# A change to a kernel

A Trainium2 kernel in raw Bass. Each change is traced through the code before it is run; then its result is given, and at the end why.

## The inputs

From the reference program:

~~~python
kernel_name = 'mk_conv_preact_d4_conv_nchw32_f53d75'
~~~

The reference program's inputs, by name, type and shape:

~~~text
x: float32 [8, 32, 256, 256]
L0_conv_w1: float32 [32, 32, 3, 3]
L0_conv_b1: float32 [32]
L0_conv_g1: float32 [32]
L0_conv_beta1: float32 [32]
L0_conv_w2: float32 [32, 32, 3, 3]
L0_conv_b2: float32 [32]
L0_conv_g2: float32 [32]
L0_conv_beta2: float32 [32]
L1_conv_t_grid: float32 [1, 256]
L1_conv_x_grid: float32 [1, 256]
L1_conv_wp1r: float32 [32, 32, 4]
L1_conv_wp1i: float32 [32, 32, 4]
L1_conv_wp2r: float32 [32, 32, 4]
L1_conv_wp2i: float32 [32, 32, 4]
L1_conv_wrr: float32 [32, 32, 4, 4]
L1_conv_wri: float32 [32, 32, 4, 4]
L2_conv_pn_g: float32 [32]
L2_conv_pn_b: float32 [32]
L2_conv_k1_ln_g: float32 [16]
L2_conv_k1_ln_b: float32 [16]
L2_conv_k1_ws: float32 [16, 128]
L2_conv_k1_wb: float32 [16, 16]
L2_conv_k1_bb: float32 [16]
L2_conv_k2_ln_g: float32 [16]
L2_conv_k2_ln_b: float32 [16]
L2_conv_k2_ws: float32 [16, 128]
L2_conv_k2_wb: float32 [16, 16]
L2_conv_k2_bb: float32 [16]
L2_conv_k3_ln_g: float32 [32]
L2_conv_k3_ln_b: float32 [32]
L2_conv_k3_ws: float32 [32, 256]
L2_conv_k3_wb: float32 [32, 32]
L2_conv_k3_bb: float32 [32]
L2_conv_k4_ln_g: float32 [32]
L2_conv_k4_ln_b: float32 [32]
L2_conv_k4_ws: float32 [32, 256]
L2_conv_k4_wb: float32 [32, 32]
L2_conv_k4_bb: float32 [32]
~~~

## The kernel

This version passes the check below. Parts that the changes do not touch are left out, as marked.

~~~python
from contextlib import ExitStack
import numpy as np
import concourse.bass as bass
from concourse import mybir
F32 = mybir.dt.float32
F32R = mybir.dt.float32r
I32 = mybir.dt.int32
ALU = mybir.AluOpType
ACT = mybir.ActivationFunctionType
P = 128
QUAD = 32
IMAGES, CH, ROWS, COLS = 8, 32, 256, 256
GROUP = P // CH
HALVES = IMAGES // GROUP
BAND = 8
BANDS = ROWS // BAND
TILE = BAND * COLS
BANK = 512
# ... lines 19 to 27 left out
def pipeline(eng, count, stages):
    deep = max(lag for lag, _ in stages)
    for t in range(deep + 1):
        for lag, step in stages:
            if t >= lag:
                step(t - lag)
    with eng.Fori(deep + 1, count) as t:
        for lag, step in stages:
            step(t - lag)
    for t in range(count, count + deep):
        for lag, step in stages:
            if t - lag < count:
                step(t - lag)
def pipeline_by_two(eng, count, stages):
    deep = max(lag for lag, _ in stages)
    first = deep + 2 - deep % 2
    def round_(number, parity):
        for lag, step in stages:
# ... lines 46 to 54 left out
def wait_past(eng, sem, value):
    if not isinstance(value, int) or value > 0:
        eng.wait_ge(sem, value)
def wait_both(eng, sem_a, value_a, sem_b, value_b):
    value_a, value_b = (v if isinstance(v, int) else eng.to_reg(v) for v in (value_a, value_b))
    wait_past(eng, sem_a, value_a)
    wait_past(eng, sem_b, value_b)
# ... lines 62 to 69 left out
        last = dve.scalar_tensor_tensor(y, t, 1.5, y, ALU.add, ALU.mult)
# ... lines 71 to 87 left out
    last = dve.scalar_tensor_tensor(y, q, RSQRT[0], y, ALU.add, ALU.mult)
# ... lines 89 to 94 left out
class Net:
# ... lines 96 to 98 left out
    def sb(self, ctx, name, shape, dt=F32):
        self.count += 1
        return ctx.enter_context(self.nc.sbuf_tensor(f"{name}_{self.count}", shape, dt))
    def ps(self, ctx, name, shape):
        self.count += 1
        return ctx.enter_context(self.nc.psum_tensor(f"{name}_{self.count}", shape, F32))
    def sem(self, ctx, name):
        self.count += 1
        if ctx not in self.sems:
            self.sems[ctx] = []
            ctx.callback(self.clear, ctx)
        self.sems[ctx].append(self.nc.alloc_semaphore(f"{name}_{self.count}"))
        return self.sems[ctx][-1]
# ... lines 112 to 114 left out
    def scratch(self, name):
        return self.nc.dram_tensor(name, [BANDS, HALVES, P, TILE], F32).ap()
def load_constants(net, ctx, names):
    nc, ins = net.nc, net.ins
    selections = [n for n in names if n.startswith("c_sel")]
    own = {n: net.sb(ctx, n, list(ins[n].shape), F32R if n in selections else F32) for n in names}
    net.c.update({n.removeprefix("c_"): tile for n, tile in own.items()})
    with ExitStack() as local:
        staged = {n: net.sb(local, "staged", list(ins[n].shape)) for n in selections}
        loaded = net.sem(local, "loaded")
# ... lines 125 to 135 left out
def norm_vectors(net, stats, average, eps, scale, bias, gamma=None, beta=None):
    nc = net.nc
    n = stats.shape[1]
    with ExitStack() as local:
# ... lines 140 to 146 left out
        loaded, own, gmean, sp_ready, gvar = (net.sem(local, k) for k in ("loaded", "own", "gmean", "spread", "gvar"))
# ... lines 148 to 189 left out
def input_stats(net, x_rows, stats):
    nc = net.nc
    span = 2
    with ExitStack() as local:
        xt = net.sb(local, "xt", [P, HALVES, span * TILE])
        part = net.sb(local, "part", [P, HALVES, span * TILE // BANK * 6])
        loaded = [net.sem(local, f"loaded{h}") for h in range(HALVES)]
# ... lines 197 to 201 left out
        def _(sp):
            def load(t):
                for h in range(HALVES):
                    wait_past(sp, used[h], t)
                    sp.dma_start(xt[:, h, :], wide[P * h:P * h + P, t, :]).then_inc(loaded[h], 16)
# ... lines 207 to 236 left out
def conv_layer(net, source, scale, bias, weights, conv_bias, target, stats, first):
# ... lines 238 to 241 left out
    with ExitStack() as local:
        def sb(name, shape, dt=F32):
            return net.sb(local, name, shape, dt)
# ... lines 245 to 254 left out
        part = sb("part", [P, HALVES, CHUNKS2 * 6])
# ... lines 256 to 261 left out
        def sem(name):
            return net.sem(local, name)
        uc_loaded, measured = ([sem(f"{k}{h}") for h in range(2)] for k in ("uc_loaded", "measured"))
        loaded, stored = ([[sem(f"{k}{parity}{h}") for h in range(2)] for parity in range(2)] for k in ("loaded", "stored"))
# ... lines 266 to 282 left out
        def _(sp):
# ... lines 284 to 286 left out
            def load(r, parity):
                for h in range(HALVES):
                    wait_both(sp, normed, 2 * (r - 2) + h + 1, squared, 2 * (r - 2) + h + 1)
                    if first:
                        rows = source[P * h:P * h + P, :].rearrange("p (r w) -> p r w", w=COLS)
                        bands = source[P * h:P * h + P, :].rearrange("p (t n) -> p t n", n=TILE)
                        main = bands[:, r, :]
                        above = rows[:, (r * BAND + ROWS - 1) % ROWS, :]
                        below = rows[:, (r * BAND + BAND) % ROWS, :]
                    else:
                        main = source[r, h]
                        above = source[(r + BANDS - 1) % BANDS, h, :, (BAND - 1) * COLS:]
                        below = source[(r + 1) % BANDS, h, :, 0:COLS]
                    sp.dma_start(xt[:, parity, h, 1:BAND + 1, :].rearrange("p r w -> p (r w)"), main).then_inc(loaded[parity][h], 16)
                    sp.dma_start(xt[:, parity, h, 0, :], above).then_inc(loaded[parity][h], 16)
                    sp.dma_start(xt[:, parity, h, BAND + 1, :], below).then_inc(loaded[parity][h], 16)
# ... lines 303 to 311 left out
            def store(r, parity, h):
                sp.wait_ge(taken_out, 2 * r + h + 1)
                sp.dma_start(target[r, h], v_sb[:, parity, h, :]).then_inc(stored[parity][h], 16)
# ... lines 315 to 389 left out
        def _(pe):
# ... lines 391 to 441 left out
            def convolve(r, h, groups):
                pe.wait_ge(uc_loaded[h], (r + 1) * 256)
                for k in groups:
                    p, o = k // 2, k % 2
                    wait_past(pe, evacuated, (2 * r + h) * 4 + k - 1)
                    for d in range(3):
                        for b in range(GROUP):
                            last = m.matmul(conv[QUAD * b:QUAD * b + QUAD, k % 2, :], w_sb[:, o, d, :],
                                            uc[:, h, b, 2 * p:2 * p + 2, d:d + COLS], start=(d == 0), stop=(d == 2),
                                            tile_position=(0, QUAD * b))
# ... lines 452 to 487 left out
        def _(dve):
# ... lines 489 to 547 left out
            def take_u(r, slot):
# ... lines 549 to 553 left out
                elif slot == 1:
# ... lines 555 to 558 left out
                    product_u(1, 2, 4, slice(0, 4), 1).then_inc(taken_u, 1)
                else:
                    product_u(1, 6, 4, slice(0, 4), 0).then_inc(taken_u, 1)
# ... lines 562 to 565 left out
            def measure(r, parity, h, chunks):
# ... lines 567 to 569 left out
                if chunks[-1] == CHUNKS2 - 1:
                    last.then_inc(measured[h], 1)
# ... lines 572 to 597 left out
def residual_layer(net, x_rows, source, scale, bias, target, stats):
    nc, c = net.nc, net.c
    CHUNKS = TILE // BANK
    with ExitStack() as local:
        def sb(name, shape, dt=F32):
            return net.sb(local, name, shape, dt)
# ... lines 604 to 607 left out
        part = sb("part", [P, HALVES, CHUNKS * 6])
# ... lines 609 to 611 left out
        def sem(name):
            return net.sem(local, name)
        x_loaded, stored = ([sem(f"{k}{h}") for h in range(2)] for k in ("x_loaded", "stored"))
        loaded = [[sem(f"loaded{parity}{h}") for h in range(2)] for parity in range(2)]
        rectified, squared, summed, read, norms, tanhs, factors, spread_ready, o_ready, added, half_ready, x1_ready, measured = (
            sem(k) for k in ("rectified", "squared", "summed", "read", "norms", "tanhs", "factors", "spread_ready",
                             "o_ready", "added", "half_ready", "x1_ready", "measured"))
        block = local.enter_context(nc.Block())
        def quad(n):
            return slice(QUAD * n, QUAD * n + QUAD)
# ... lines 622 to 624 left out
        def two_bands(eng, band, ahead=0):
# ... lines 626 to 635 left out
        def _(sp):
            def load(r, parity):
                for h in range(HALVES):
                    wait_past(sp, squared, 2 * (r - 2) + h + 1)
                    sp.dma_start(tt[:, parity, h, :], source[r, h]).then_inc(loaded[parity][h], 16)
# ... lines 641 to 645 left out
            def store(r, _):
                for h in range(HALVES):
                    wait_both(sp, x1_ready, 2 * r + h + 1, half_ready, 2 * r + h + 1)
                    sp.dma_start(target[r, h], x1[:, h, :]).then_inc(stored[h], 16)
            pipeline_by_two(sp, BANDS, [(0, load), (2, store), (1, load_x)])
            for h in range(HALVES):
                sp.wait_ge(stored[h], 16 * BANDS)
        @block.scalar
        def _(act):
            a = nc.scalar
            def squares(r, parity, h):
                act.wait_ge(loaded[parity][h], 8 * (r - parity) + 16)
                wait_past(act, o_ready, 2 * (r - 2) + h + 1)
                t, rectified_t = tt[:, parity, h, :], r_sb[:, parity, h, :]
                a.activation(rectified_t, t, ACT.Relu, bias=bias, scale=scale).then_inc(rectified, 1)
                wait_past(act, summed, 2 * (r - 1) + h + 1)
# ... lines 662 to 667 left out
            def evacuate(r, h):
                wait_past(act, stored[h], 16 * r)
                wait_past(act, measured, 2 * (r - 1) + h + 1)
# ... lines 671 to 684 left out
        def _(pe):
            mm = nc.tensor
            def sum_squares(r, h):
# ... lines 688 to 696 left out
                last.then_inc(summed, 1)
            def spread_factors(r, h):
                pe.wait_ge(factors, r + 1)
                wait_past(pe, o_ready, 2 * r + h)
# ... lines 701 to 705 left out
            def add(r, h):
                pe.wait_ge(x_loaded[h], 16 * r + 16)
                wait_past(pe, x1_ready, 2 * r + h)
                for n in range(2):
                    mm.matmul(total[:, n, :], c["ident"][:], xt[:, h, cols(2 + n)], start=True, stop=False)
                pe.wait_ge(o_ready, 2 * r + h + 1)
                for n in range(2):
                    last = mm.matmul(total[:, n, :], c["ident"][:], o_sb[:, h, cols(2 + n)], start=False, stop=True)
                last.then_inc(added, 1)
# ... lines 715 to 728 left out
        def _(dve):
            v = nc.vector
            def product(r, parity, h):
                wait_past(dve, added, 2 * (r - 1) + h + 1)
                dve.wait_ge(spread_ready, 2 * r + h + 1)
                v.tensor_tensor(o_sb[:, h, :], r_sb[:, parity, h, :], spread[:].rearrange("p n w -> p (n w)"), ALU.mult).then_inc(o_ready, 1)
            def add(r, h):
                dve.wait_ge(x_loaded[h], 16 * r + 16)
                wait_past(dve, stored[h], 16 * r)
                dve.wait_ge(o_ready, 2 * r + h + 1)
                v.tensor_tensor(x1[:, h, ON_DVE], o_sb[:, h, ON_DVE], xt[:, h, ON_DVE], ALU.add).then_inc(half_ready, 1)
            def norm(r):
                dve.wait_ge(summed, 2 * r + 2)
# ... lines 742 to 760 left out
            def measure(r, h):
# ... lines 762 to 766 left out
                last.then_inc(measured, 1)
# ... lines 768 to 782 left out
MODES = 4
KP = CH * MODES
SUB = ROWS // 2
def spread_table(net, vectors, table):
    nc = net.nc
    with ExitStack() as local:
        wide = net.sb(local, "wide", [P, HALVES, P])
        rows = net.ps(local, "rows", [P, HALVES, P])
        ready, done = net.sem(local, "wide_ready"), net.sem(local, "rows_ready")
# ... lines 792 to 803 left out
def pole_kernels(net, g1, g2):
    nc, ins = net.nc, net.ins
    N = CH * KP
    with ExitStack() as local:
# ... lines 808 to 813 left out
        consts, inverse, transformed, kept = (net.sem(local, k) for k in ("consts", "inverse", "transformed", "kept"))
        poles = [net.sem(local, f"poles{n}") for n in range(2)]
        block = local.enter_context(nc.Block())
        CHUNKS = N // BANK
        PER = BANK // KP
        @block.sync
        def _(sp):
            sp.dma_start(dft[:], ins["c_dft"]).then_inc(consts, 16)
            sp.dma_start(freq[:], ins["c_freq"]).then_inc(consts, 16)
            for n, name in enumerate(("x_grid", "t_grid")):
                sp.dma_start(grid[:, n, :], ins[name][:, 0:3].to_broadcast([P, 3])).then_inc(consts, 16)
# ... lines 825 to 828 left out
        def _(dve):
            v = nc.vector
            dve.wait_ge(consts, 64)
# ... lines 832 to 867 left out
        def _(act):
            a = nc.scalar
            for n in range(2):
                for k in range(CHUNKS):
                    act.wait_ge(transformed, n * CHUNKS + k + 1)
                    i = slice(PER * k, PER * k + PER)
                    real, imag = (acc[:, k % 2, z, :].rearrange("p (i m) -> p i m", m=KP) for z in range(2))
                    if n == 0:
                        a.copy(g1[:, i, 0, :], real)
                        a.copy(g1[:, i, 1, :], imag).then_inc(kept, 1)
                    else:
                        a.mul(g2[:, i, 0, :], imag, -1.0)
                        a.copy(g2[:, i, 1, :], real)
                        a.copy(g2[:, i, 2, :], imag).then_inc(kept, 1)
def residues(net, source, scale_table, bias_table, g1, g2, coef):
    nc, ins = net.nc, net.ins
    with ExitStack() as local:
        rows = net.sb(local, "rows", [P, 2, IMAGES, COLS])
        xs = net.sb(local, "xs", [P, IMAGES, SUB])
        t_sb = net.sb(local, "t_sb", [P, 2, IMAGES, 2, KP])
        res = net.sb(local, "res", [P, CH, 2, MODES])
        prod = net.sb(local, "prod", [P, 4, 2, 2, 2, KP])
        acc = net.sb(local, "acc", [P, 4, 2, 2, 2, KP])
        mask = net.sb(local, "mask", [P, KP])
        t_ps = net.ps(local, "t_ps", [P, 2, 2, 2, KP])
        o_ps = net.ps(local, "o_ps", [P, 4, 2, 2, KP])
        consts, t_ready, t_kept, o_ready, weighted, added, sampled = (net.sem(local, k) for k in (
            "consts", "t_ready", "t_kept", "o_ready", "weighted", "added", "sampled"))
        cleared = net.sem(local, "cleared")
        loaded = [net.sem(local, f"loaded{j}") for j in range(2)]
        block = local.enter_context(nc.Block())
        PAIRS = CH // 2
        @block.sync
        def _(sp):
            sp.dma_start(res[:], ins["res"]).then_inc(consts, 16)
            sp.dma_start(mask[:], ins["c_mask"]).then_inc(consts, 16)
            def load(t):
                for j in range(2):
                    wait_past(sp, sampled, (2 * (t - 1) + j + 1))
                    for b in range(IMAGES):
                        src = source[:, b // GROUP, CH * (b % GROUP) + 2 * t + j, :]
                        src = src.rearrange("r (y z w) -> r y z w", z=2, w=COLS)[:, :, 0, :]
                        sp.dma_start(rows[:, j, b, :], src).then_inc(loaded[j], 16)
            pipeline(sp, PAIRS, [(0, load)])
        @block.vector
        def _(dve):
            v = nc.vector
            def sample(t, j):
                dve.wait_ge(loaded[j], 128 * t + 128)
                wait_past(dve, t_ready, 4 * (2 * t + j))
                for b in range(IMAGES):
                    col = b * CH + 2 * t + j
# ... lines 920 to 922 left out
            def weight(t, j, pairs):
                i = 2 * t + j
                for b in pairs:
                    dve.wait_ge(o_ready, 4 * i + b + 1)
                    wait_past(dve, added, 4 * (i - 1) + b + 1)
                    for z in range(2):
                        last = v.tensor_tensor(prod[:, b, z].rearrange("p c z (k q) -> p (c z) k q", q=MODES),
                                               o_ps[:, b].rearrange("p c z (k q) -> p (c z) k q", q=MODES),
                                               res[:, i, z, :].unsqueeze(1).unsqueeze(1).to_broadcast([P, 4, CH, MODES]),
                                               ALU.mult)
                    last.then_inc(weighted, 1)
            dve.wait_ge(consts, 32)
            v.memset(acc[:], 0.0).then_inc(cleared, 1)
            pipeline(dve, PAIRS, [(2, lambda t: weight(t, 1, (0, 1))), (1, lambda t: sample(t, 1)), (2, lambda t: weight(t, 1, (2, 3))),
                                  (1, lambda t: weight(t, 0, (0, 1))), (0, lambda t: sample(t, 0)), (1, lambda t: weight(t, 0, (2, 3)))])
            dve.wait_ge(added, 4 * CH)
            for b in range(4):
                re, im = coef[:, 2 * b:2 * b + 2, 0, :], coef[:, 2 * b:2 * b + 2, 1, :]
# ... lines 941 to 943 left out
            flat = coef.rearrange("p a z n -> p (a z) n")
            v.tensor_tensor(flat, flat, mask[:].unsqueeze(1).to_broadcast([P, 2 * IMAGES, KP]), ALU.mult)
            v.drain()
        @block.gpsimd
        def _(pool):
            pool.wait_ge(cleared, 1)
            def add(t):
                for j in range(2):
                    i = 2 * t + j
                    for b in range(4):
                        pool.wait_ge(weighted, 4 * i + b + 1)
                        wait_past(pool, added, 4 * (i - 1) + b + 1)
                        dst = acc[:, b].rearrange("p z c y n -> p (z c y n)")
                        nc.gpsimd.tensor_tensor(dst, dst, prod[:, b].rearrange("p z c y n -> p (z c y n)"),
                                                ALU.add).then_inc(added, 1)
            pipeline(pool, PAIRS, [(0, add)])
        @block.scalar
        def _(act):
            def keep(t):
                for j in range(2):
                    i = 2 * t + j
                    for b in range(4):
                        act.wait_ge(t_ready, 4 * i + b + 1)
                        wait_past(act, o_ready, 4 * (i - 2) + b + 1)
                        nc.scalar.copy(t_sb[:, j, 2 * b:2 * b + 2], t_ps[:, b % 2]).then_inc(t_kept, 1)
            pipeline(act, PAIRS, [(0, keep)])
        @block.tensor
        def _(pe):
            m = nc.tensor
            def first(t, j):
                i = 2 * t + j
                pe.wait_ge(sampled, i + 1)
                for b in range(4):
                    wait_past(pe, t_kept, 4 * i + b - 1)
                    for k in range(2):
                        last = m.matmul(t_ps[:, b % 2, k].rearrange("p z n -> p (z n)"), xs[:, 2 * b + k, :],
                                        g1[:, i].rearrange("p z n -> p (z n)"), start=True, stop=True)
                    last.then_inc(t_ready, 1)
            def second(t, j):
                i = 2 * t + j
                for b in range(4):
                    pe.wait_ge(t_kept, 4 * i + b + 1)
                    wait_past(pe, weighted, 4 * (i - 1) + b + 1)
                    for k in range(2):
                        dst = o_ps[:, b, k].rearrange("p z n -> p (z n)")
                        m.matmul(dst, t_sb[:, j, 2 * b + k, 0, :], g2[:, i, 1:3].rearrange("p z n -> p (z n)"),
                                 start=True, stop=False)
                        last = m.matmul(dst, t_sb[:, j, 2 * b + k, 1, :], g2[:, i, 0:2].rearrange("p z n -> p (z n)"),
                                        start=False, stop=True)
                    last.then_inc(o_ready, 1)
            pipeline(pe, PAIRS, [(0, lambda t: first(t, 0)), (1, lambda t: second(t, 1)),
                                 (0, lambda t: first(t, 1)), (0, lambda t: second(t, 0))])
TWO_PI_1 = 6.28125
TWO_PI_2 = float(np.float32(np.round((2 * np.pi - TWO_PI_1) * 2 ** 21) / 2 ** 21))
TWO_PI_3 = float(2 * np.pi - TWO_PI_1 - TWO_PI_2)
ROUND = 1.5 * 2 ** 23
# ... lines 1000 to 1022 stand in the diff
        def _(sp):
# ... lines 1024 to 1077 stand in the diff
                v.drain()
                v.tensor_scalar(turns[:], ang[:], float(1 / (2 * np.pi)), ROUND, ALU.mult, ALU.add)
                v.drain()
                v.tensor_scalar(turns[:], turns[:], ROUND, None, ALU.subtract)
                for c in (TWO_PI_1, TWO_PI_2, TWO_PI_3):
                    v.drain()
                    v.scalar_tensor_tensor(ang[:], turns[:], -c, ang[:], ALU.mult, ALU.add)
                v.drain()
                v.tensor_scalar(ang[:], ang[:], PI_BELOW, -PI_BELOW, ALU.min, ALU.max)
# ... lines 1087 to 1150 stand in the diff
    GROUPS = CH // 2
    with ExitStack() as local:
        mean, var, d, e, g, y, t = (net.sb(local, k, [P, CH, IMAGES]) for k in ("mean", "var", "d", "e", "g", "y", "t"))
        ones = net.sb(local, "ones", [P, P])
        pick = net.sb(local, "pick", [P, P])
        pm = net.ps(local, "pm", [P, 2, BANK])
        s_mean, s_gm, s_e, s_gv = (net.sem(local, k) for k in ("mean", "gmean", "spread", "gvar"))
        block = local.enter_context(nc.Block())
        flat = lambda a: a[:].rearrange("p i a -> p (i a)")
        @block.tensor
        def _(pe):
            pe.wait_ge(s_mean, 1)
            nc.tensor.matmul(pm[:, 0, 0:N], ones[:], flat(mean), start=True, stop=True).then_inc(s_gm, 1)
            pe.wait_ge(s_e, 1)
            nc.tensor.matmul(pm[:, 1, 0:N], ones[:], flat(e), start=True, stop=True).then_inc(s_gv, 1)
        @block.vector
        def _(dve):
            v = nc.vector
            six = stats.rearrange("p i (a s) -> p i a s", s=6)
            def over_pairs(dst, src):
                s4 = src.rearrange("p (g two a) -> p g two a", two=2, a=IMAGES)
                d4 = dst[:].rearrange("p (g two) a -> p g two a", two=2)
                v.tensor_copy(flat(t), src)
                v.drain()
                t4 = t[:].rearrange("p (g two) a -> p g two a", two=2)
                for k in range(2):
                    v.tensor_tensor(d4[:, :, k, :], t4[:, :, 0, :], t4[:, :, 1, :], ALU.add)
                v.drain()
            v.memset(ones[:], 0.5 / P)
            v.tensor_tensor(mean[:], six[:, :, :, 1], six[:, :, :, 4], ALU.add)
            v.tensor_tensor(d[:], six[:, :, :, 1], six[:, :, :, 4], ALU.subtract)
            v.tensor_tensor(var[:], six[:, :, :, 2], six[:, :, :, 5], ALU.add)
            v.drain()
            v.tensor_scalar(mean[:], mean[:], 0.5, None, ALU.mult).then_inc(s_mean, 1)
# ... lines 1185 to 1188 left out
            v.scalar_tensor_tensor(var[:], var[:], 1.0 / BANK, d[:], ALU.mult, ALU.add)
# ... lines 1190 to 1203 left out
            for src, dst in ((y, scale), (g, bias)):
                for h in range(HALVES):
                    own = src[:, :, GROUP * h:GROUP * h + GROUP].rearrange("p i a -> p a i")
                    v.tensor_tensor(pick[:].rearrange("p (a i) -> p a i", a=GROUP), own,
                                    c["ident"][:].rearrange("p (a i) -> p a i", a=GROUP), ALU.mult)
                    v.drain()
                    v.reduce_sum(dst[:, h:h + 1], pick[:], axis=mybir.AxisListType.X)
                    v.drain()
BASES = 8
def kan_constants(net, ctx):
# ... lines 1214 to 1218 left out
    k["grown"] = net.sb(ctx, "grown", [P, HALVES, P])
# ... lines 1220 to 1223 left out
def prepare_kan(net, k, scale, bias):
    nc, ins = net.nc, net.ins
    with ExitStack() as local:
        shift = net.ps(local, "shift", [P, HALVES])
        scale_of, more_of = (net.sb(local, n, [P, GROUP, HALVES]) for n in ("scale_of_image", "one_more"))
        loaded, shifted = (net.sem(local, s) for s in ("loaded", "shifted"))
# ... lines 1230 to 1233 left out
        def _(sp):
            for n in names:
                sp.dma_start(k[n][:], ins[n]).then_inc(loaded, 16)
            for n in range(GROUP):
                for g in range(GROUP):
                    sp.dma_start(scale_of[QUAD * n:QUAD * n + QUAD, g, :], scale[QUAD * g:QUAD * g + QUAD, :]).then_inc(loaded, 16)
            sp.wait_ge(loaded, 16 * count)
        @block.tensor
        def _(pe):
            pe.wait_ge(loaded, 16 * count)
            nc.tensor.matmul(shift[:], k["c_center"][:, 0, :], bias, start=True, stop=True).then_inc(shifted, 1)
        @block.vector
        def _(dve):
            v = nc.vector
            vec = k["kan_vec"]
            dve.wait_ge(loaded, 16 * count)
            v.tensor_scalar(more_of[:], scale_of[:], 1.0, None, ALU.add)
            v.drain()
            for h in range(HALVES):
                for n in range(GROUP):
                    rows = slice(QUAD * n, QUAD * n + QUAD)
                    for g in range(GROUP):
                        own = slice(QUAD * g, QUAD * g + QUAD)
                        v.tensor_scalar(k["pn_center"][rows, h, own], k["c_center"][rows, 0, rows], scale_of[rows, g, h:h + 1], None, ALU.mult)
                        v.tensor_scalar(k["grown"][rows, h, own], net.c["ident"][rows, rows], more_of[rows, g, h:h + 1], None, ALU.mult)
# ... lines 1259 to 1275 left out
NORMS = (PN,) + KANS
MOVED_BY_ACT = (PN,)
LARGEST = 3.0e38
UNITS = 128
# ... lines 1280 to 1323 left out
        last, at = self.items[self.index[kind, self.middle] - 1]
        return last, t + (at - self.middle)
def window_layer(net, k, source, bias, target, stats):
    nc, c = net.nc, net.c
    TILES = BANDS * HALVES
    CHUNKS = TILE // BANK
    PAIRS = BASES // 2
# ... lines 1331 to 1337 left out
    with ExitStack() as local:
        def sb(name, shape, dt=F32):
            return net.sb(local, name, shape, dt)
        X, R, Z, W, D = (sb(n, [P, TILE]) for n in ("x", "x_to_x3", "z", "silu_z", "back_k2"))
        Y, U = sb("y", [P, 2, TILE]), sb("silu_y", [P, 2, TILE])
        kin, ku = sb("kin", [P, 2, TILE]), sb("ku", [P, 2, TILE])
        turned, B = sb("columns_first", [P, TILE]), sb("back_k1", [P, TILE])
# ... lines 1345 to 1348 left out
        part = sb("part", [P, CHUNKS * 6])
        norm, out = (net.ps(local, n, [P, CHUNKS, BANK]) for n in ("norm", "out"))
        norm_flat, out_flat = (a[:].rearrange("p n c -> p (n c)") for a in (norm, out))
        def sem(name):
            return net.sem(local, name)
        def sem_of(name, kinds):
            return {kind: net.sem(local, f"{name}{kind}") for kind in kinds}
        centered, moved, squared, var_ready, var_taken, factors, spread_ready, scaled = (sem_of(n, NORMS) for n in (
            "centered", "moved", "squared", "var_ready", "var_taken", "factors", "spread_ready", "scaled"))
        (normed, args, exps, ratios, grown, used, copied_y, copied_u, summed, measured, x_loaded, r_loaded, stored) = (
            sem(n) for n in ("normed", "args", "exps", "ratios", "grown", "used", "copied_y", "copied_u", "summed",
# ... lines 1360 to 1378 left out
        def after(t, first=1):
# ... lines 1380 to 1384 left out
        class Round:
            def __init__(self, number, parity):
                self.number, self.parity = number, parity
            def due(self, unit, position):
                if (unit - position) % UNITS:
                    return None, 0
                ahead = (unit - position) // UNITS
# ... lines 1392 to 1404 left out
        def _(sp):
# ... lines 1406 to 1413 left out
            def load_r(t, h):
                pieces = chunks_first(source[band(t, h), h])
                wait_both(sp, stored, 16 * t, measured, t)
                for n in range(CHUNKS):
                    sp.dma_start(R[rows(n), :].rearrange("c (g w) -> c g w", g=GROUP), pieces[n]).then_inc(r_loaded, 16)
            def store(t, h):
                tile_ = target[band(t, h), h]
                sp.wait_ge(evacuated[K4], t + 1)
                sp.dma_start(tile_, R[:]).then_inc(stored, 16)
# ... lines 1423 to 1434 left out
            def give_back(kind, t):
                if kind == K1:
                    wait_both(sp, used, BASES * slot_no(K3, t - 1) + (SILU_AT + 1) if after(t) else 0, evacuated[kind], t + 1)
                else:
                    wait_both(sp, summed, t, evacuated[kind], t + 1)
                for i in range(G):
                    sp.dma_start(back[kind][P // G * i:P // G * i + P // G].rearrange("p (z n) -> p z n", z=BAND),
                                 ku[:, kind - K1, COLS * i:COLS * i + COLS]).then_inc(back_loaded[kind], 16)
# ... lines 1443 to 1459 left out
            sp.wait_ge(stored, 16 * TILES)
        @block.scalar
        def _(act):
            a = nc.scalar
            def move(kind, t, h):
                act.wait_ge(centered[kind], t + 1)
                if kind == PN:
                    a.activation(X[:], norm_flat, ACT.Identity, bias=k["pn_shift"][:, h:h + 1]).then_inc(moved[kind], 1)
                else:
                    a.activation(norm_in(kind, h), norm_flat, ACT.Identity).then_inc(moved[kind], 1)
            def square(kind, t, h):
# ... lines 1471 to 1473 left out
                act.wait_ge(moved[kind], t + 1)
                a.activation(sq[:], norm_in(kind, h), ACT.Square).then_inc(squared[kind], 1)
            def tanh(kind, t, h):
# ... lines 1477 to 1483 left out
                else:
                    if after(t):
                        act.wait_ge(used, BASES * slot_no(K4, t - 1) + (SILU_AT + 1))
                    act.wait_ge(summed, t + 1)
                    a.activation(W[:], Z[:], ACT.Tanh, scale=0.5).then_inc(tanh_ready[kind], 1)
            def anchor(kind, j, t, h):
# ... lines 1490 to 1492 left out
                if after(b):
                    act.wait_ge(used, BASES * b + (2 * j + 1 - BASES))
                    act.wait_ge(grown, PAIRS * b + (j + 1 - PAIRS))
                a.activation(ex[:, j], norm_out(kind, h), ACT.Square, bias=k["offset"][:, kind - 1, 2 * j:2 * j + 1]).then_inc(args, 1)
            def exp(kind, j, t, h):
                act.wait_ge(args, PAIRS * slot_no(kind, t) + (j + 1))
                a.activation(ex[:, j], ex[:, j], ACT.Exp, scale=-1.0).then_inc(exps, 1)
            def growth(kind, t, h):
                act.wait_ge(scaled[kind], t + 1)
                wait_past(act, grown, PAIRS * slot_no(kind, t))
                a.activation(ratio[:], norm_out(kind, h), ACT.Exp, bias=k["ratio_b"][:, kind - 1:kind], scale=2.0).then_inc(ratios, 1)
            def evacuate(kind, t, h):
                act.wait_ge(used, BASES * slot_no(kind, t) + BASES)
                dst = R[:] if kind == K4 else silu_of(kind, h)
                a.activation(dst, out_flat, ACT.Identity, bias=out_b(kind, h)).then_inc(evacuated[kind], 1)
# ... lines 1508 to 1538 left out
        def _(dve):
# ... lines 1540 to 1544 left out
            def turn_y(t, h):
                dve.wait_ge(normed, t + 1)
                wait_past(dve, ku_loaded[K2], 128 * t)
                v.tensor_copy(columns_first(turned[:]), rows_first(Y[:, h])).then_inc(copied_y, 1)
            def turn_u(t, h):
                dve.wait_ge(u_ready[PN], t + 1)
                dve.wait_ge(kin_loaded[K2], 128 * t + 128)
                v.tensor_copy(columns_first(turned[:]), rows_first(U[:, h])).then_inc(copied_u, 1)
            def move(kind, t, h):
# ... lines 1554 to 1559 left out
                v.tensor_copy(norm_in(kind, h), norm_flat).then_inc(moved[kind], 1)
# ... lines 1561 to 1583 left out
            def total(t, h):
# ... lines 1585 to 1588 left out
                v.scalar_tensor_tensor(rows_first(Z[:]), rows_first(out_flat), out_b(K3, h), columns_first(D[:]), ALU.add,
                                       ALU.add).then_inc(summed, 1)
# ... lines 1591 to 1598 left out
            def grow(kind, j, t, h):
# ... lines 1600 to 1638 left out
        def _(pe):
# ... lines 1640 to 1678 left out
            def variance(kind, t, h):
                norm_banks_free("variance", kind, t)
                pe.wait_ge(squared[kind], t + 1)
                for i in range(GROUP):
                    for quarter in range(CHUNKS):
                        block_ = P * (GROUP * quarter + i)
                        last = m.matmul(norm[rows(quarter), 0, 0:P], k["c_kan_ones"][:, 0 if kind in (K1, K2) else 1, i, :],
                                        sq[:, block_:block_ + P], start=(i == 0), stop=(i == GROUP - 1),
                                        tile_position=(0, QUAD * quarter))
# ... lines 1688 to 1751 left out
def pattern_layer(net, source, scale, bias, out):
    nc, c = net.nc, net.c
    WEIGHT = 0.5 / 255
    DIRS = list(PATTERN)
    TERMS = [(direction, opposite) for direction in DIRS for opposite in (False, True)]
    CHUNKS = TILE // BANK
    with ExitStack() as local:
# ... lines 1759 to 1767 left out
        loaded = [[net.sem(local, f"loaded{parity}{h}") for h in range(HALVES)] for parity in range(2)]
        stored = [net.sem(local, f"stored{h}") for h in range(HALVES)]
        block = local.enter_context(nc.Block())
        bands = out.rearrange("b c r w -> (b c) (r w)").rearrange("p (t n) -> p t n", n=TILE)
        def quad(g):
            return slice(QUAD * g, QUAD * g + QUAD)
# ... lines 1774 to 1778 left out
        def _(sp):
            def load(r, parity):
                for h in range(HALVES):
                    pieces = ((slice(1, BAND + 1), source[r, h]), (slice(0, 1), source[(r + BANDS - 1) % BANDS, h, :, TILE - COLS:]),
                              (slice(HALO - 1, HALO), source[(r + 1) % BANDS, h, :, 0:COLS]))
                    wait_both(sp, x_taken, 2 * (r - 2) + h + 1, diff_ready, len(DIRS) * (2 * (r - 2) + h + 1))
                    for rows, src in pieces:
                        sp.dma_start(xt[:, parity, h, rows, 1:COLS + 1], src.rearrange("p (r w) -> p r w", w=COLS)).then_inc(
                            loaded[parity][h], 16)
            def store(r, _):
                for h in range(HALVES):
                    pieces = [bands[P * h:P * h + P, r, BANK * k:BANK * k + BANK].rearrange("(g c) w -> c g w", g=GROUP) for k in range(CHUNKS)]
                    sp.wait_ge(out_ready, 2 * r + h + 1)
                    for k in range(CHUNKS):
                        sp.dma_start(pieces[k], ot[quad(k), h, :].rearrange("c (g w) -> c g w", g=GROUP)).then_inc(stored[h], 16)
# ... lines 1794 to 1798 left out
        def _(dve):
# ... lines 1800 to 1806 left out
            for g in range(GROUP):
                own = c["ident"][quad(g), quad(g)]
# ... lines 1809 to 1819 left out
            def differences(r, parity, h):
# ... lines 1821 to 1827 left out
                for n, (dr, dc) in enumerate(DIRS):
                    rows, columns = region(dr, dc)
# ... lines 1830 to 1842 left out
        def _(act):
            a = nc.scalar
            act.wait_ge(prepared, 1)
            def tanh(r, h, n):
                act.wait_ge(diff_ready, len(DIRS) * (2 * r + h) + n + 1)
                rows, columns = region(*DIRS[n])
# ... lines 1849 to 1907 left out
def build_program(nc, ins, out):
    with ExitStack() as ctx:
        net = Net(nc, ctx, ins)
# ... lines 1911 to 1913 left out
        SW = BANDS * TILE // BANK * 6
        stats = net.sb(ctx, "stats", [P, HALVES, SW])
# ... lines 1916 to 1929 left out
        with ExitStack() as local:
            coef = net.sb(local, "coef", [P, IMAGES, 2, KP])
# ... lines 1932 to 1948 left out
def shape_constants():
# ... lines 1950 to 1963 left out
    turn = 2 * np.pi * ((p[:, None] * p[None]) % SUB) / SUB
# ... lines 1965 to 2021 left out
def kernel(**inputs):
# ... lines 2023 to 2026 left out
    ins = {n: nc.dram_tensor("in_" + n, v.shape, mybir.dt.from_np(v.dtype), kind="ExternalInput").ap()
# ... lines 2028 to 2032 left out
~~~

## The check

Each version is built for the chip and then run in the instruction-level simulator with its race detector on. The run must end, and the outputs must be finite and agree with the reference within bounds. A version can fail by a data race, a semaphore race, a deadlock, NaN or inf, wrong values, a read of memory that it has not written, or a refusal by the build. The simulator fills memory that was never written with NaN and refuses most reads of bytes that still belong to an earlier tile.

## Change 1, to the kernel above

~~~diff
--- before.py
+++ after.py
@@ -1000,23 +1000,42 @@
 PI_BELOW = 3.1415925
 def evaluate_residues(net, source, coef, target, stats):
     nc, ins = net.nc, net.ins
+    DEEP = 4
+    SETS = IMAGES // GROUP
+    BLOCK = KP // GROUP
     with ExitStack() as local:
         w = net.sb(local, "w", [P, 2, 2, CH])
         z = net.sb(local, "z", [P, 2, COLS])
         grow, ang, turns, sine, cosine = (net.sb(local, k, [P, 2, COLS]) for k in ("grow", "ang", "turns", "sin", "cos"))
-        e1, e2 = net.sb(local, "e1", [P, 2, 3, COLS]), net.sb(local, "e2", [P, 2, 2, COLS])
-        tmp = net.sb(local, "tmp", [P, 2, 2, COLS])
+        e1, e2 = net.sb(local, "e1", [P, 2, 2, COLS]), net.sb(local, "e2", [P, DEEP, 2, COLS])
+        e1_all = net.sb(local, "e1_all", [P, 2, GROUP, BANK])
+        by_image = net.sb(local, "by_image", [P, 3, SETS, GROUP, BLOCK])
+        tmp = net.sb(local, "tmp", [P, SETS, GROUP, 2, COLS])
         xin, xout = net.sb(local, "xin", [P, 2, IMAGES, BANK]), net.sb(local, "xout", [P, 2, IMAGES, BANK])
         part = net.sb(local, "part", [P, IMAGES * 6])
         half_pi = net.sb(local, "half_pi", [P, 1])
-        t_ps, o_ps = net.ps(local, "t_ps", [P, 2, BANK]), net.ps(local, "o_ps", [P, 2, BANK])
-        consts, angles, sines, grown, waves, t_ready, t_kept, o_ready, summed, measured = (net.sem(local, k) for k in (
-            "consts", "angles", "sines", "grown", "waves", "t_ready", "t_kept", "o_ready", "summed", "measured"))
+        t_ps, o_ps = net.ps(local, "t_ps", [P, GROUP, BANK]), net.ps(local, "o_ps", [P, GROUP, BANK])
+        consts, angles, sines, grown, waves, t_ready, t_kept, o_ready, summed, turned = (net.sem(local, k) for k in (
+            "consts", "angles", "sines", "grown", "waves", "t_ready", "t_kept", "o_ready", "summed", "turned"))
+        signed = net.sem(local, "signed")
         loaded = [net.sem(local, f"loaded{j}") for j in range(2)]
         stored = [net.sem(local, f"stored{j}") for j in range(2)]
+        copied = [net.sem(local, f"copied{j}") for j in range(2)]
         block = local.enter_context(nc.Block())
-        PAIRS = CH // 2
-        PREPARED, COMBINED = 1, 6
+        ROUNDS = CH // DEEP
+        COPIES = 16 * GROUP
+        def quad(g):
+            return slice(QUAD * g, QUAD * g + QUAD)
+        def staged(*steps):
+            stages = []
+            for j in range(DEEP):
+                for ahead, step in steps:
+                    own = (j + ahead - 2) % DEEP
+                    lag = (1 if j + ahead < 2 else 0)
+                    stages.append((lag, lambda t, own=own, step=step: step(t, own)))
+            return stages
+        def turn(t, j):
+            return 2 * t + j // 2
         def rows_of(tensor, a, i):
             return tensor[:, a // GROUP, CH * (a % GROUP) + i, :].rearrange("r (z n) -> r z n", n=2 * COLS)
         @block.sync
@@ -1024,54 +1043,66 @@
             sp.dma_start(w[:], ins["poles"]).then_inc(consts, 16)
             sp.dma_start(z[:, 0, :], ins["x_grid"].to_broadcast([P, COLS])).then_inc(consts, 16)
             sp.dma_start(z[:, 1, :], ins["t_grid"].to_broadcast([P, COLS])).then_inc(consts, 16)
+            for r in range(GROUP):
+                for g in range(GROUP):
+                    for part_ in range(2):
+                        sp.dma_start(by_image[quad(r), part_, :, g, :],
+                                     coef[quad(g), r::GROUP, part_, quad(g)]).then_inc(turned, 16)
             def load(t, j):
-                wait_past(sp, summed, IMAGES * (2 * (t - 1) + j + 1))
+                wait_past(sp, summed, IMAGES * (DEEP * t + j - 1))
                 for a in range(IMAGES):
-                    sp.dma_start(xin[:, j, a, :], rows_of(source, a, 2 * t + j)).then_inc(loaded[j], 16)
-            def store(t, j):
-                for a in range(IMAGES):
-                    sp.wait_ge(summed, IMAGES * (2 * t + j) + a + 1)
-                    sp.dma_start(rows_of(target, a, 2 * t + j), xout[:, j, a, :]).then_inc(stored[j], 16)
-            pipeline(sp, PAIRS, [(1, lambda t: store(t, 0)), (0, lambda t: load(t, 0)),
-                                 (1, lambda t: store(t, 1)), (0, lambda t: load(t, 1))])
+                    sp.dma_start(xin[:, j % 2, a, :], rows_of(source, a, DEEP * t + j)).then_inc(loaded[j % 2], 16)
+            def copy(t, j):
+                i = DEEP * t + j
+                sp.wait_ge(waves, i + 1)
+                wait_past(sp, t_ready, SETS * (i - 1))
+                for r in range(GROUP):
+                    for g in range(GROUP):
+                        sp.dma_start(e1_all[quad(r), j % 2, g, :], e1[quad(g), j % 2].rearrange("p z n -> p (z n)")).then_inc(
+                            copied[j % 2], 16)
+            def store(images):
+                def step(t, j):
+                    for a in images:
+                        sp.wait_ge(summed, IMAGES * (DEEP * t + j) + a + 1)
+                        sp.dma_start(rows_of(target, a, DEEP * t + j), xout[:, j % 2, a, :]).then_inc(stored[j % 2], 16)
+                return step
+            pipeline(sp, ROUNDS, staged((0, store(range(0, 5))), (2, copy), (0, store(range(5, IMAGES))), (2, load)))
             for j in range(2):
-                sp.wait_ge(stored[j], 16 * IMAGES * PAIRS)
+                sp.wait_ge(stored[j], 16 * IMAGES * CH // 2)
         @block.scalar
         def _(act):
             s = nc.scalar
             act.wait_ge(consts, 48)
             def growth(t, j):
-                i = 2 * t + j
+                i = DEEP * t + j
                 wait_past(act, waves, i)
                 for n in range(2):
                     last = s.activation(grow[:, n, :], z[:, n, :], ACT.Exp, scale=w[:, n, 0, bass.ds(i, 1)])
                 last.then_inc(grown, 1)
             def waves_of(t, j):
-                i = 2 * t + j
-                act.wait_ge(angles, i + 1)
+                act.wait_ge(angles, DEEP * t + j + 1)
                 s.activation(sine[:], ang[:], ACT.Sin)
                 s.activation(cosine[:], turns[:], ACT.Sin, bias=half_pi[:, 0:1], scale=-1.0).then_inc(sines, 1)
-            def keep(t, j, images):
-                for a in images:
-                    n = IMAGES * (2 * t + j) + a
+            def keep(group):
+                def step(t, j):
+                    n = SETS * (DEEP * t + j) + group
                     act.wait_ge(t_ready, n + 1)
-                    wait_past(act, o_ready, n - 1)
-                    s.copy(tmp[:, a % 2].rearrange("p z n -> p (z n)"), t_ps[:, a % 2, :]).then_inc(t_kept, 1)
-            stages = []
-            for j in range(2):
-                lag, other = 1 - j, 1 - j
-                stages += [(1, lambda t, j=j: keep(t, j, range(0, 2))), (lag, lambda t, j=other: growth(t, j)),
-                           (1, lambda t, j=j: keep(t, j, range(2, 5))), (lag, lambda t, j=other: waves_of(t, j)),
-                           (1, lambda t, j=j: keep(t, j, range(5, IMAGES)))]
-            pipeline(act, PAIRS, stages)
+                    wait_past(act, o_ready, GROUP * (n - 1))
+                    for h in range(2):
+                        s.copy(tmp[:, group, 2 * h:2 * h + 2].rearrange("p a z n -> p (a z n)"),
+                               t_ps[:, 2 * h:2 * h + 2].rearrange("p a n -> p (a n)")).then_inc(t_kept, 1)
+                return step
+            pipeline(act, ROUNDS, staged((0, keep(1)), (2, growth), (2, waves_of), (1, keep(0))))
         @block.vector
         def _(dve):
             v = nc.vector
             v.memset(half_pi[:], 0.5 * np.pi)
             v.drain()
+            dve.wait_ge(turned, 16 * 2 * GROUP * GROUP)
+            v.tensor_scalar(by_image[:, 2], by_image[:, 1], -1.0, None, ALU.mult).then_inc(signed, 1)
             dve.wait_ge(consts, 48)
             def prepare(t, j):
-                i = 2 * t + j
+                i = DEEP * t + j
                 wait_past(dve, sines, i)
                 for n in range(2):
                     v.tensor_scalar(ang[:, n, :], z[:, n, :], w[:, n, 1, bass.ds(i, 1)], None, ALU.mult)
@@ -1087,64 +1118,72 @@
                 v.drain()
                 v.scalar_tensor_tensor(turns[:], ang[:], -1.0, ang[:], ALU.mult, ALU.max).then_inc(angles, 1)
             def combine(t, j):
-                i = 2 * t + j
+                i = DEEP * t + j
                 dve.wait_ge(sines, i + 1)
                 dve.wait_ge(grown, i + 1)
-                wait_past(dve, o_ready, IMAGES * (i - 1))
-                v.tensor_tensor(e1[:, j, 1, :], grow[:, 0, :], cosine[:, 0, :], ALU.mult)
-                v.tensor_tensor(e1[:, j, 2, :], grow[:, 0, :], sine[:, 0, :], ALU.mult)
-                v.scalar_tensor_tensor(e1[:, j, 0, :], grow[:, 0, :], -1.0, sine[:, 0, :], ALU.mult, ALU.mult)
+                wait_past(dve, copied[j % 2], COPIES * turn(t, j))
+                wait_past(dve, o_ready, IMAGES * (i - 3))
+                v.tensor_tensor(e1[:, j % 2, 0, :], grow[:, 0, :], cosine[:, 0, :], ALU.mult)
+                v.tensor_tensor(e1[:, j % 2, 1, :], grow[:, 0, :], sine[:, 0, :], ALU.mult)
                 v.tensor_tensor(e2[:, j, 0, :], grow[:, 1, :], cosine[:, 1, :], ALU.mult)
                 v.scalar_tensor_tensor(e2[:, j, 1, :], grow[:, 1, :], -1.0, sine[:, 1, :], ALU.mult, ALU.mult).then_inc(waves, 1)
-            def add(t, j, images):
-                if images[0] == 0:
-                    dve.wait_ge(loaded[j], 16 * IMAGES * (t + 1))
-                    wait_past(dve, stored[j], 16 * IMAGES * t)
-                for a in images:
-                    dve.wait_ge(o_ready, IMAGES * (2 * t + j) + a + 1)
-                    v.scalar_tensor_tensor(xout[:, j, a, :], o_ps[:, a % 2, :], 1.0 / (SUB * SUB), xin[:, j, a, :],
-                                           ALU.mult, ALU.add).then_inc(summed, 1)
-                    v.drain()
-                    v.bn_stats(part[:, 6 * a:6 * a + 6], xout[:, j, a, :])
-                if images[-1] == IMAGES - 1:
-                    v.drain()
-                    v.tensor_copy(stats[:, 2 * t + j, :], part[:])
-                    v.drain()
-            stages = []
-            for j in range(2):
-                lag, other = 1 - j, 1 - j
-                stages += [(1, lambda t, j=j: add(t, j, range(0, PREPARED))), (lag, lambda t, j=other: prepare(t, j)),
-                           (1, lambda t, j=j: add(t, j, range(PREPARED, COMBINED))), (lag, lambda t, j=other: combine(t, j)),
-                           (1, lambda t, j=j: add(t, j, range(COMBINED, IMAGES)))]
-            pipeline(dve, PAIRS, stages)
+            def add(images):
+                def step(t, j):
+                    if images[0] == 0:
+                        dve.wait_ge(loaded[j % 2], 16 * IMAGES * (turn(t, j) + 1))
+                        wait_past(dve, stored[j % 2], 16 * IMAGES * turn(t, j))
+                    for a in images:
+                        dve.wait_ge(o_ready, IMAGES * (DEEP * t + j) + a + 1)
+                        v.scalar_tensor_tensor(xout[:, j % 2, a, :], o_ps[:, a % GROUP, :], 1.0 / (SUB * SUB), xin[:, j % 2, a, :],
+                                               ALU.mult, ALU.add).then_inc(summed, 1)
+                        v.drain()
+                        v.bn_stats(part[:, 6 * a:6 * a + 6], xout[:, j % 2, a, :])
+                    if images[-1] == IMAGES - 1:
+                        v.drain()
+                        v.tensor_copy(stats[:, DEEP * t + j, :], part[:])
+                        v.drain()
+                return step
+            pipeline(dve, ROUNDS, staged((0, add(range(0, 1))), (2, prepare), (0, add(range(1, 5))), (2, combine),
+                                         (0, add(range(5, IMAGES)))))
         @block.tensor
         def _(pe):
             m = nc.tensor
-            def contract(t, j):
-                i = 2 * t + j
-                pe.wait_ge(waves, i + 1)
-                def modes(a):
-                    n = IMAGES * i + a
-                    wait_past(pe, t_kept, n - 1)
-                    m.matmul(t_ps[:, a % 2, :], coef[:, a, 0, :], e1[:, j, 1:3].rearrange("p z n -> p (z n)"),
-                             start=True, stop=False)
-                    m.matmul(t_ps[:, a % 2, :], coef[:, a, 1, :], e1[:, j, 0:2].rearrange("p z n -> p (z n)"),
-                             start=False, stop=True).then_inc(t_ready, 1)
-                def image(a):
-                    n = IMAGES * i + a
-                    pe.wait_ge(t_kept, n + 1)
-                    wait_past(pe, summed, n - 1)
-                    for s in range(2):
-                        dst = o_ps[:, a % 2, COLS * s:COLS * s + COLS]
-                        m.matmul(dst, tmp[:, a % 2, 0, s::2], e2[:, j, 0, :], start=True, stop=False)
-                        last = m.matmul(dst, tmp[:, a % 2, 1, s::2], e2[:, j, 1, :], start=False, stop=True)
-                    last.then_inc(o_ready, 1)
-                modes(0)
-                for a in range(IMAGES):
-                    if a + 1 < IMAGES:
-                        modes(a + 1)
-                    image(a)
-            pipeline(pe, PAIRS, [(1, lambda t: contract(t, 0)), (1, lambda t: contract(t, 1))])
+            pe.wait_ge(signed, 1)
+            kept_due = pe.alloc_register("kept_due")
+            pe.reg_mov(kept_due, 2)
+            def modes(group):
+                def step(t, j):
+                    n = SETS * (DEEP * t + j) + group
+                    if group == 0:
+                        pe.wait_ge(copied[j % 2], COPIES * (turn(t, j) + 1))
+                    if not isinstance(n, int) or n > 0:
+                        pe.wait_ge(t_kept, kept_due)
+                        pe.reg_add(kept_due, kept_due, 2)
+                    for part_, columns, first, moved in ((0, slice(0, BANK), True, slice(0, BANK)),
+                                                         (2, slice(0, COLS), False, slice(COLS, BANK)),
+                                                         (1, slice(COLS, BANK), False, slice(0, COLS))):
+                        for r in range(GROUP):
+                            for g in range(GROUP):
+                                last = m.matmul(t_ps[quad(g), r, columns], by_image[quad(r), part_, group, g, :],
+                                                e1_all[quad(r), j % 2, g, moved], start=first, stop=not first,
+                                                tile_position=(QUAD * r, QUAD * g))
+                    last.then_inc(t_ready, 1)
+                return step
+            def image(images):
+                def step(t, j):
+                    i = DEEP * t + j
+                    for a in images:
+                        n, group = IMAGES * i + a, a // GROUP
+                        pe.wait_ge(t_kept, 2 * (SETS * i + group) + a % GROUP // 2 + 1)
+                        wait_past(pe, summed, n - 3)
+                        for s in range(2):
+                            dst = o_ps[:, a % GROUP, COLS * s:COLS * s + COLS]
+                            m.matmul(dst, tmp[:, group, a % GROUP, 0, s::2], e2[:, j, 0, :], start=True, stop=False)
+                            last = m.matmul(dst, tmp[:, group, a % GROUP, 1, s::2], e2[:, j, 1, :], start=False, stop=True)
+                        last.then_inc(o_ready, 1)
+                return step
+            pipeline(pe, ROUNDS, staged((0, image(range(0, 2))), (0, modes(1)), (0, image(range(2, 6))), (1, modes(0)),
+                                        (0, image(range(6, IMAGES)))))
 def norm_vectors_by_image(net, stats, scale, bias):
     nc, c = net.nc, net.c
     N = CH * IMAGES
~~~

### Trace

1. The hunks, in order.
- Allocation hunk: `e1` loses its third plane, `e2` becomes 4 deep, and `e1_all`, `by_image` and a larger `tmp` appear. `t_ps` and `o_ps` become 4 banks each. `measured` goes; `turned`, `signed` and `copied[2]` come. `COPIES`, `staged` and `turn` are new.
- Sync hunk: 32 DMAs fill `by_image`, `copy` fills `e1_all`, and `store` is split.
- Scalar hunk: `keep` takes one group of four images in two halves.
- Vector hunk: a negated third plane of `by_image`, then `prepare`, `combine` and `add` per item.
- Tensor hunk: `modes` as 32x32 tiles, `image` by ranges, and the register `kept_due`.

2. Schedule. `own = (j + ahead - 2) % DEEP` with a lag of 1 when `j + ahead < 2` means that slot s = 4t+j handles item s+ahead-2. For t=0, j=1, ahead=1 this gives item 0. For t=8 (the epilogue), only lagged steps run: items 30 and 31 for ahead 0, item 31 for ahead 1. All 32 items are handled once. `turn` = 2t + j//2 equals i//2, the earlier uses of that parity.

3. PSUM and SBUF. `t_ps` and `o_ps` are 4 x 2 KiB each, 16 KiB in all, the whole of PSUM. `window_layer` also takes 8 banks, so no printed allocation conflicts. New SBUF: `e1_all` 16 KiB, `tmp` 16 KiB, `by_image` 3 KiB, `xin`/`xout` 64 KiB as before; about 124 KiB in this function. The allocations around the call are partly left out, so no total can be formed.

4. Arithmetic of `modes`. Plane 0 writes c0·[cos, sin] over 512 columns, plane 2 (= -c1) adds sin into columns 0:256, and plane 1 adds cos into 256:512. The old pair gave c0·cos - c1·sin and c0·sin + c1·cos, which is the same. Using only the diagonal quadrant blocks of `coef` needs the mask to be zero elsewhere. The mask values are left out; `residues` multiplies `coef` by it as its last step.

5. Do different row tiles share a bank? Row tile r writes `t_ps[quad(g), r, columns]`, bank r alone. The Trainium skill's PSUM page forbids two row tiles in one bank at once and allows column tiles on different quadrants, so this layout keeps to it. The plane 0 matmul starts bank r, quadrant g; on the chip the later two add where its bits are set.

6. `by_image`. Its DMAs number 4·4·2 = 32, so 512 on `turned`, and DVE waits for `16 * 2 * GROUP * GROUP` = 512. DVE then writes plane 2 and raises `signed`, on which PE waits. The count is exact.

7. `kept_due`. Step n=0 skips the wait; n=1 waits for 2, n=2 for 4, and n in general for 2n. `keep` adds 2 per step, so step n-1's read of `t_ps` is finished. The `pe.reg_add(kept_due, kept_due, 2)` line keeps this right through the loop.

8. `keep` and `image`. `keep` step n waits for `o_ready` >= 4(n-1), so group n-2, which last used `tmp[:, group]`, is done. Image n waits for `t_kept` at its own half and for `summed` >= n-3, so image n-4 has left its bank. For item 0, image 0 waits for `t_kept` >= 1, and image 2 for 2.

9. Can these block? In slot s, PE's `modes(1)` of item s-2 needs group 0 of that item kept, which ACT did at the end of slot s-1. ACT's `keep(0)` of item s-1 needs `o_ready` >= 8(s-2)+4, images 0 to 3 of item s-2, which PE issues before `modes(0)` of item s-1. No cycle shows.

10. `copy`, by hand. The lines are `for r in range(GROUP):`, `for g in range(GROUP):`, then one `sp.dma_start(e1_all[quad(r), j % 2, g, :], ...)` with `.then_inc(copied[j % 2], 16)`. That is 16 DMAs, 16·16 = 256 per item. The constant is `COPIES = 16 * GROUP` = 64. Does any wait make up the difference?

11. PE, item 0: `pe.wait_ge(copied[j % 2], COPIES * (turn(t, j) + 1))` waits for `copied[0]` >= 64 while up to 256 is in flight. The matmuls then read `e1_all[quad(r), 0, g, ...]` for all sixteen (r, g). No other wait of PE lies between: `n` is 0, so the `t_kept` wait is skipped. The `signed` wait concerns `by_image` only. The read of twelve of the sixteen blocks is therefore not ordered after its write, even if the first four DMAs made up the 64.

12. They need not be the first four. The DMA page of the Trainium skill states that completion on one issuing engine is not FIFO, and that where several DMAs in flight share one semaphore, an intermediate value does not say which bytes landed. So the value 64 can be met by many mixtures of the sixteen DMAs' increments.

13. Later trips. Item 2 (turn 1) waits for `copied[0]` >= 128, which item 0's copies alone already reach at 256. Item 30 (turn 15) waits for 1024 where 4096 is due. PE then reads buffers that still hold item i-2's waves, or are being rewritten.

14. The same constant stands in `wait_past(dve, copied[j % 2], COPIES * turn(t, j))`. For item 2 it waits for 64 of 256, so by itself it does not show that the DMAs have read `e1[:, 0]`. `o_ready` >= 8(i-3) is negative there and skipped.

15. The remaining waits. `copy` waits for `t_ready` >= 2(i-1), so item i-2 has been read from `e1_all`. `e2` is 4 deep and `o_ready` >= 8(i-3) frees item i-4. `load` waits for `summed` >= 8(i-1) and `add` for 128·(turn+1) on `loaded`, 8 DMAs of 16 each, which is exact. `stored` likewise counts 128 per item and ends at 16·8·16.

16. Weighing. The fault found is `COPIES`, a quarter of what `copy` adds. It is met on every schedule at PE's first `modes(0)`: a wait for 64 that the increments of sixteen unordered DMAs can meet in different ways. The wait comes before the matmul reads of `e1_all`, so the semaphore race should be met first. The data race on `e1_all` follows directly from it, and unwritten or stale values are possible beyond that. The forecast is a failure by a semaphore race, with a data race as the near alternative.

Verdict before the run: it fails with a semaphore race (chance of passing: 3 in 100).

### Result

The version failed with a semaphore race.

~~~text
SemaphoreRace: PE (I-12928) waits for semaphore $115 copied0_283 >= 64, which can be met by SP (I-10843) (incremented it to 16), SP (I-10844) (incremented it to 32), SP (I-10845) (incremented it to 48), SP (I-10846) (incremented it to 64) and also by SP (I-10847) (incremented it to 80), SP (I-10848) (incremented it to 96), SP (I-10849) (incremented it to 112), SP (I-10850) (incremented it to 128): on hardware the wait may pass after either.
~~~

## Why change 1 failed

Another version passed the same check. Against the failing version (the hunks that bear on the fault; 2 others are left out):

~~~diff
--- before.py
+++ after.py
@@ -1020,6 +1020,8 @@
         signed = net.sem(local, "signed")
         loaded = [net.sem(local, f"loaded{j}") for j in range(2)]
         stored = [net.sem(local, f"stored{j}") for j in range(2)]
+        put_done = [net.sem(local, f"put_done{j}") for j in range(2)]
+        bounced = nc.dram_tensor("e1_bounced", [2, P, BANK], F32).ap()
         copied = [net.sem(local, f"copied{j}") for j in range(2)]
         block = local.enter_context(nc.Block())
         ROUNDS = CH // DEEP
@@ -1052,21 +1054,21 @@
                 wait_past(sp, summed, IMAGES * (DEEP * t + j - 1))
                 for a in range(IMAGES):
                     sp.dma_start(xin[:, j % 2, a, :], rows_of(source, a, DEEP * t + j)).then_inc(loaded[j % 2], 16)
+            def put(t, j):
+                sp.wait_ge(waves, DEEP * t + j + 1)
+                sp.dma_start(bounced[j % 2], e1[:, j % 2].rearrange("p z n -> p (z n)")).then_inc(put_done[j % 2], 16)
             def copy(t, j):
-                i = DEEP * t + j
-                sp.wait_ge(waves, i + 1)
-                wait_past(sp, t_ready, SETS * (i - 1))
+                wait_both(sp, put_done[j % 2], 16 * (turn(t, j) + 1), t_ready, SETS * (DEEP * t + j - 1))
                 for r in range(GROUP):
-                    for g in range(GROUP):
-                        sp.dma_start(e1_all[quad(r), j % 2, g, :], e1[quad(g), j % 2].rearrange("p z n -> p (z n)")).then_inc(
-                            copied[j % 2], 16)
+                    sp.dma_start(e1_all[quad(r), j % 2], bounced[j % 2].rearrange("(g p) n -> p g n", g=GROUP)).then_inc(
+                        copied[j % 2], 16)
             def store(images):
                 def step(t, j):
                     for a in images:
                         sp.wait_ge(summed, IMAGES * (DEEP * t + j) + a + 1)
                         sp.dma_start(rows_of(target, a, DEEP * t + j), xout[:, j % 2, a, :]).then_inc(stored[j % 2], 16)
                 return step
-            pipeline(sp, ROUNDS, staged((0, store(range(0, 5))), (2, copy), (0, store(range(5, IMAGES))), (2, load)))
+            pipeline(sp, ROUNDS, staged((0, store(range(0, 5))), (2, put), (0, store(range(5, IMAGES))), (2, copy), (2, load)))
             for j in range(2):
                 sp.wait_ge(stored[j], 16 * IMAGES * CH // 2)
         @block.scalar
~~~

`COPIES = 16 * GROUP` is 64, but `copy` issues GROUP x GROUP = 16 DMAs per item, each adding 16 to `copied[j % 2]`: 256. For item 0, PE's `pe.wait_ge(copied[j % 2], COPIES * (turn(t, j) + 1))` asks for 64 with all sixteen free to be in flight. The message shows it: I-10843 to I-10846 bring `copied0_283` from 0 to 64, and I-10847 to I-10850 carry it on to 128, so the wait may be met by either set.

The rule that a wait must not be reachable by an increment it did not count, unless that increment is ordered after the wait or after the increments it counted, is the checker's; the message reports a breach of it. The DMA page of the Trainium skill gives the reason: DMAs from one issuing engine need not complete in FIFO order, and an intermediate value of a shared semaphore does not tell which bytes landed.

The repair drops the inner `for g` loop. Each item now has four DMAs, each fetching all four quadrants from `bounced`, so 4 x 16 = 64 equals `COPIES`. The new `put`, with `put_done`, fills `bounced` first. This cures the fault: the value waited for is the full count.

By that page a chip could be harmed: PE could read blocks of `e1_all` that had not landed (not run).

The trace in hindsight. The forecast was right. Step 10 decided it by setting 256 against the constant 64, and steps 11 and 12 placed the failure at the first `modes(0)`, the wait for 64 in the message.

Step 14's short wait, DVE's for 64 of 256 before it rewrites `e1`, was not reported. The passing version does not have it: 64 per item is now the full count, and `copy` waits for `put_done` first.

Steps 3 and 4 touch left-out lines (the surrounding SBUF allocations, the mask values) and say so. The passing run gives no sign of trouble from either, in the simulator alone.

To carry over. When a change adds a loop of DMAs on one semaphore, multiply the DMAs per item by 16 and compare that with the constant in each wait on it; a smaller constant can be met by part of the DMAs, in any mixture.
